# A change to a kernel

A Trainium2 kernel in raw Bass. Each change is traced through the code before it is run; then its result is given, and at the end why.

## The inputs

From the reference program:

~~~python
kernel_name = 'mk_seq_postln_d1_jaxref_r4_d4c86f'
_drawn_inputs = setup_inputs
def setup_inputs(seed: int=0):
    np.random.seed(seed)
    _w = jnp.asarray
    def _L0_attn_setup():
        import jax, jax.numpy as jnp
        import numpy as np
        B, T, D = (2, 512, 1024)
        H = 32
        HKV = 1
        HD = D // H
        key = jax.random.key(seed)
        ks = jax.random.split(key, 9)
        s = lambda fan_in: 1.0 / np.sqrt(fan_in)
        return {'x': jax.random.normal(ks[0], (B, T, D), dtype=jnp.float32), 'wq_w': jax.random.normal(ks[1], (H * HD, D), dtype=jnp.float32) * s(D), 'wq_b': jax.random.normal(ks[2], (H * HD,), dtype=jnp.float32) * 0.02, 'wk_w': jax.random.normal(ks[3], (HKV * HD, D), dtype=jnp.float32) * s(D), 'wk_b': jax.random.normal(ks[4], (HKV * HD,), dtype=jnp.float32) * 0.02, 'wv_w': jax.random.normal(ks[5], (HKV * HD, D), dtype=jnp.float32) * s(D), 'wv_b': jax.random.normal(ks[6], (HKV * HD,), dtype=jnp.float32) * 0.02, 'wo_w': jax.random.normal(ks[7], (D, H * HD), dtype=jnp.float32) * s(H * HD), 'wo_b': jax.random.normal(ks[8], (D,), dtype=jnp.float32) * 0.02}
    _L0_attn_in = _L0_attn_setup()
    def _L0_ffn_setup():
        import jax, jax.numpy as jnp
        import numpy as np
        FP8_MAX = 448.0
        EPS = 1e-12
        key = jax.random.key(seed)
        kx, kw = jax.random.split(key)
        x = jax.random.normal(kx, (8, 512, 1024), dtype=jnp.float32)
        weight = jax.random.normal(kw, (1024, 1024), dtype=jnp.float32) * 0.02
        return {'x': x, 'weight': weight}
    _L0_ffn_in = _L0_ffn_setup()
    _d = {'L0_attn_x': _L0_attn_in['x'], 'L0_attn_wq_w': _L0_attn_in['wq_w'], 'L0_attn_wq_b': _L0_attn_in['wq_b'], 'L0_attn_wk_w': _L0_attn_in['wk_w'], 'L0_attn_wk_b': _L0_attn_in['wk_b'], 'L0_attn_wv_w': _L0_attn_in['wv_w'], 'L0_attn_wv_b': _L0_attn_in['wv_b'], 'L0_attn_wo_w': _L0_attn_in['wo_w'], 'L0_attn_wo_b': _L0_attn_in['wo_b'], 'L0_ffn_weight': _L0_ffn_in['weight']}
    _x0 = _d['L0_attn_x']
    _d['L0_attn_x'] = jax.random.normal(jax.random.fold_in(jax.random.key(seed), 1), (2, 2048, 1024), dtype=_x0.dtype)
    del _x0
    return _d
def setup_inputs(seed=0):
    import zlib
    import numpy as np
    out = dict(_drawn_inputs(seed))
    spreads = {}
    factors = {'L0_attn_wq_b': 31.818, 'L0_attn_wk_b': 64.0, 'L0_attn_wo_b': 3.015}
    for name, (base, spread) in spreads.items():
        noise = np.random.default_rng([zlib.crc32(name.encode()), seed]).standard_normal(out[name].shape)
        drawn = base * np.exp(spread * noise) if base else spread * noise
        out[name] = jnp.asarray(drawn.astype(out[name].dtype))
    for name, factor in factors.items():
        out[name] = (out[name] * factor).astype(out[name].dtype)
    return out
~~~

## The kernel

This version passes the check below. Parts that the changes do not touch are left out, as marked.

~~~python
from contextlib import ExitStack
import concourse.bass as bass
from concourse import mybir
F32 = mybir.dt.float32
F32R = mybir.dt.float32r
BF16 = mybir.dt.bfloat16
I32 = mybir.dt.int32
ALU = mybir.AluOpType
ACT = mybir.ActivationFunctionType
AX = mybir.AxisListType
RMAX = bass.bass_isa.ReduceOp.max
P = 128
# ... lines 13 to 17 left out
def build(nc, x_t, x, w_qkv, b_qkv, w_o, b_o, w_f, out, B, T, H):
    D = x.shape[1]
    HD = D // H
    KT = D // P
    NB = 512
    TB = B * T // NB
    JB = T // NB
    QT = NB // P
    TT = T // P
    TILES = B * TT
    HG = P // HD
    G = H // HG
    MT = G + 1
# ... lines 31 to 39 left out
    NORMS = G // HG
    LN = 6
    LN2 = 6
    assert HG == 4 and NH == 2 and TB == KT and G == 2 * QT and JB % 2 == 0 and TT % 2 == 0 and TILES % 4 == 0
# ... lines 44 to 46 left out
    wf_sim_d = nc.dram_tensor("wf_sim_d", (P, KT, D), F32).ap()
    x1_d = nc.dram_tensor("x1_d", (TILES, P, D), F32).ap()
    x_tiles = x.rearrange("(n p) d -> n p d", p=P)
    x_pairs = x.rearrange("(n i p) d -> n i p d", i=2, p=P)
    xb_d = nc.dram_tensor("xb_d", (TILES, P, D), F32).ap()
    xb_pairs = xb_d.rearrange("(n i) p d -> n i p d", i=2)
    out_tiles = out.rearrange("(n p) d -> n p d", p=P)
    ctx = ExitStack()
    def sem(name):
        return ctx.enter_context(nc.semaphore(name))
    with ctx:
# ... lines 58 to 60 left out
        amax_x = sb("amax_x", [P, TILES])
        amax_w = sb("amax_w", [P, KT])
        small = sb("small", [P, 32])
# ... lines 64 to 71 left out
        with ExitStack() as s:
            w_hi = sb("w_hi", [P, MT, KT, P], F32R, s)
            w_lo = sb("w_lo", [P, G, KT, P], F32R, s)
# ... lines 75 to 79 left out
            xt_raw = sb("xt_raw", [P, KT, NB], F32, s)
            xt_hi = sb("xt_hi", [P, 2, KT, NB], F32R, s)
# ... lines 82 to 86 left out
            bias = sb("bias", [P, MT], F32, s)
# ... lines 88 to 91 left out
            wf_tile = sb("wf_tile", [P, D], F32, s)
# ... lines 93 to 95 left out
            bo = sb("bo", [P, D], F32, s)
            x_row = sb("x_row", [P, 2, D], F32, s)
            zeros = x_row[:, 1, 0:NB]
            k_square = kv_sum[:].bitcast(BF16).rearrange("p (a n) -> p a n", n=NB)
            xt_lo = (xt_lo0, xt_lo1)
            wo_stage = xt_raw[:].rearrange("p (s a) n -> p s (a n)", s=4)
# ... lines 102 to 142 left out
            x1 = sb("x1", [P, 4, D], F32, s)
        bank = ctx.enter_context(nc.psum_tensor("bank", [P, 8, 512], F32))
        Y_BANK, DEN_BANK, KV_BANK = 7, 6, 6
        consts = sem("consts")
        passed = sem("passed")
        w_in = [sem("w_in0"), sem("w_in1")]
# ... lines 149 to 155 stand in the diff
        qkv_done = sem("qkv_done")
        raw_ready = sem("raw_ready")
        kv_upper = sem("kv_upper")
        kv_added = sem("kv_added")
        kv_copies = sem("kv_copies")
        sq_ready = sem("sq_ready")
# ... lines 162 to 175 left out
        bound_steps = sem("bound_steps")
# ... lines 177 to 190 left out
        bo_in = sem("bo_in")
        fixed = sem("fixed")
        x_row_in = [sem("x_row_in0"), sem("x_row_in1")]
        x_row_added = sem("x_row_added")
        xb_sent = [sem("xb_sent0"), sem("xb_sent1")]
# ... lines 196 to 217 left out
        piece_clip = sem("piece_clip")
        piece_sent = sem("piece_sent")
# ... lines 220 to 250 left out
        for n in range(len(groups)):
            at = (begins[n] + lengths[n] + 2) // 2
            den_at.append(max(at, den_at[-1] + 2) if n else at)
        group_of_den = {at: n for n, at in enumerate(den_at[:-1])}
# ... lines 255 to 259 left out
        LAST_A, LAST_B = TILES - 2, TILES - 1
        LAST_GROUP = len(groups) - 1
        WF_ORDER = (6, 7, 4, 5, 0, 1, 2, 3)
        def places(q):
# ... lines 264 to 267 left out
            elif p == len(pairs) - 2:
# ... lines 269 to 273 left out
            return [base + at for at in names]
        def at_place(name):
            return {places(q)[name]: q for q in range(TILES) if places(q)[name] < STEPS}
# ... lines 277 to 280 left out
        for q in range(LAST_A):
            at = places(q)
            for half, first, last in ((0, at[HALF0], at[HALF0_END]), (1, at[HALF1], at[HALF1_END])):
                for place in range(first // 2, last // 2 + 1):
                    fillers.setdefault(place, []).append((q, half, place - first // 2, (last - first) // 2 + 1))
# ... lines 286 to 288 left out
        def key_tile(s):
            n, t = steps[s]
            b, i = tiles[groups[n][0]]
            return b * TT + (i if t == 0 else t - 1)
        def attended(n):
            q, u = groups[n]
# ... lines 295 to 300 stand in the diff
        def one(ap):
            return ap.rearrange("p a n -> p (a n)")
        def flat(ap):
            return ap.rearrange("p k n -> p (k n)")
        block = ctx.enter_context(nc.Block())
        @block.sync
        def _(sp):
            sp.dma_start(bias[:], b_qkv).then_inc(b_in, 16)
            def load_w(m):
                if m >= 2:
# ... lines 311 to 366 stand in the diff
                q, u = groups[n]
                b, i = tiles[q]
                return b * JB + i // QT, slice(u * H // 2, (u + 1) * H // 2), slice(i % QT * P, (i % QT + 1) * P)
            def load_queries(n):
                tb, heads, cols = part_of(n)
                for rows, src in ((0, q_hi_h), (HD, q_lo_h), (2 * HD, q_hi_h)):
                    sp.dma_start(q_st[n % 3][rows:rows + HD].bitcast(F32), src[tb, :, heads, cols]).then_inc(q_in[n % 3], 16)
            def load_maxima(n):
                tb, heads, cols = part_of(n)
                sp.dma_start(q_st[n % 3][SR:SM].bitcast(F32), max_d[:, tb, heads, cols]).then_inc(q_in[n % 3], 16)
            for s in part_sent:
# ... lines 378 to 390 stand in the diff
            sp.sem_inc(project_over, 1)
            needed = sp.value_load(flag[0:1, 0:1], min_val=0, max_val=1)
            with sp.If(needed == 1):
                q_hi_m = q_hi_d.rearrange("t (h p) n -> h p t n", p=HD)
                q_lo_m = q_lo_d.rearrange("t (h p) n -> h p t n", p=HD)
                for s in part_sent:
                    sp.wait_ge(s, 32 * (TB * G // 2 + 1))
                with sp.Fori(0, B) as b:
                    blocks = bass.ds(b * JB, JB)
                    with sp.Fori(0, H // 2) as hp:
                        for r in range(2):
                            n = b * H + r + hp * 2
                            head = bass.ds(hp * 2 + r, 1)
# ... lines 404 to 413 left out
            sp.wait_ge(q_zeroed, 1)
            sp.sem_inc(q_in[0], 16)
            load_queries(1)
            load_maxima(1)
            sp.wait_ge(wo_cut, KT)
# ... lines 419 to 425 stand in the diff
            def store_row(q):
                sp.wait_ge(scaled, q + 1)
                sp.dma_start(x1_d[tile_row(q)], res[:, q % 2]).then_inc(x1_sent[q % 2], 16)
            for s in range(STEPS):
                if s < STEPS:
# ... lines 431 to 435 left out
                if s in row_at:
# ... lines 437 to 440 left out
                    sp.dma_start(res[:, q % 2], xb_d[tile_row(q)]).then_inc(res_in[q % 2], 16)
# ... lines 442 to 455 left out
            sp.wait_ge(x1_sent[1], 16 * (TILES // 2 - 1))
            sp.wait_ge(measured, LAST_B - 1)
            sp.dma_start(res[:, LAST_B % 2], xb_d[tile_row(LAST_B)]).then_inc(res_in[LAST_B % 2], 16)
# ... lines 459 to 468 left out
            for i in range(2):
                sp.wait_ge(x1_sent[i], 16 * (TILES // 2))
            with sp.Fori(1, TILES // 4) as i:
                for r in range(4):
                    sp.wait_ge(f_read, i * 4 + r + 1)
                    sp.dma_start(x1[:, r], x1_d[bass.ds(i * 4 + r, 1)].rearrange("a p d -> p (a d)")).then_inc(x1_in[r], 16)
            for i in range(2):
                sp.wait_ge(y_sent[i], 16 * (TILES // 2 + 1))
        @block.gpsimd
        def _(pool):
            pool.sem_inc(xt_cut, 2)
# ... lines 480 to 506 left out
            def inverse_deviation(moments, done, before):
                wait_apart(pool, done, before + (NH + 1))
                nc.gpsimd.tensor_scalar(moments[:, 1:2], moments[:, 1:2], LN_EPS, None, ALU.add).then_inc(done, 1)
                wait_apart(pool, done, before + (NH + 2))
                nc.gpsimd.tensor_tensor(moments[:, 2:3], moments[:, 1:2], exponent[:], ALU.pow).then_inc(done, 1)
# ... lines 512 to 551 stand in the diff
                nc.gpsimd.tensor_copy(keys[0:SR, blocks], kv[0:SR, blocks]).then_inc(k_hi_cut, 1)
            nc.gpsimd.memset(keys[SR:SM].bitcast(F32), -1.0).then_inc(fixed, 1)
            nc.gpsimd.memset(q_st[0][SR:SM].bitcast(F32), 0.0).then_inc(q_zeroed, 1)
            pool.wait_ge(q_zeroed, 1)
            pool.wait_ge(fixed, FIXED)
# ... lines 557 to 573 left out
            def clip(i, r):
# ... lines 575 to 577 left out
                nc.gpsimd.tensor_scalar(x_sim[:, r % 2], x1[:, r % 4], small[:, 14:15], FP8_MAX, ALU.mult, ALU.min).then_inc(sim_ready, 1)
                wait_apart(pool, sim_ready, n * 2 + 1)
                nc.gpsimd.tensor_scalar(x_sim[:, r % 2], x_sim[:, r % 2], -FP8_MAX, None, ALU.max).then_inc(sim_ready, 1)
            with pool.Fori(0, TILES // 4 - 1) as i:
# ... lines 582 to 584 left out
            i = TILES // 4 - 1
# ... lines 586 to 590 left out
        def _(act):
            act.sem_inc(raw_ready, 2)
            act.sem_inc(sq_ready, 2)
            act.sem_inc(p_done, 2)
            act.sem_inc(pv_moved, 2)
            for s in part_sent:
# ... lines 597 to 610 stand in the diff
                rows = slice(m * P, (m + 1) * P)
                act.dma_start(q_hi_d[bass.ds(tb, 1), rows].rearrange("a p n -> p (a n)"), part_hi[:, m % 2].bitcast(F32)).then_inc(part_sent[m % 2], 16)
                act.dma_start(q_lo_d[bass.ds(tb, 1), rows].rearrange("a p n -> p (a n)"), part_lo[:, m % 2].bitcast(F32)).then_inc(part_sent[m % 2], 16)
            def add_bias(tb, m, at):
                act.wait_ge(qkv_done, tb * MT + (at + 1 + 2 * MT))
                if m == G:
                    nc.scalar.activation(kv_sum[:], bank[2 * HD:P, KV_BANK], ACT.Copy).then_inc(kv_upper, 1)
                    act.wait_ge(kv_added, tb + 1)
                    for c in range(3):
                        nc.scalar.activation(one(kv[c * HD:(c + 1) * HD, bass.ds(tb, 1)]), kv_sum[0:HD], ACT.Identity, bias=bias[0:HD, G:MT]).then_inc(kv_copies, 1)
                    nc.scalar.activation(one(kv[SR:P, bass.ds(tb, 1)]), kv_sum[HD:2 * HD], ACT.Identity, bias=bias[HD:2 * HD, G:MT]).then_inc(kv_copies, 1)
                    act.wait_ge(kv_copies, tb * 4 + 4)
                    act.sem_inc(raw_ready, 1)
                else:
                    u = tb * G + m
                    act.wait_ge(lo_cut, u + 1)
# ... lines 627 to 637 stand in the diff
                    act.wait_ge(k_norm_done, tb - 1)
                nc.scalar.activation(k_square[0:HD, tb % 2], kv[0:HD, tb], ACT.Square).then_inc(k_sq, 1)
            def upper_wo(k):
                act.wait_ge(wo_in[k % 4], 16 * (k // 4 + 1))
                nc.scalar.activation(wo_hi[:, k], wo_stage[:, k % 4], ACT.Copy).then_inc(wo_hi_cut, 1)
            act.wait_ge(fixed, FIXED - 1)
            add_bias(TB - 1, G, 0)
            for m in range(G):
# ... lines 646 to 652 left out
            send(TB - 1, G - 1)
            upper_wo(G - 1)
            act.wait_ge(flag_ready, 1)
            needed = act.value_load(flag[0:1, 0:1], min_val=0, max_val=1)
            with act.If(needed == 1):
                act.sem_inc(m_sent, 32 * JB)
                with act.Fori(0, B) as b:
                    with act.Fori(0, H) as h:
                        act.wait_ge(m_lo_cut, b * H + h + 2)
                        for c, part in ((0, max_hi), (1, max_lo)):
                            for j in range(JB):
                                act.dma_start(max_d[c].rearrange("t h (q p) -> (t h) q p", p=P)[bass.ds(b * (JB * H) + j * H + h, 1)].rearrange("a q p -> (a q) p"),
                                              part[j * QT:(j + 1) * QT].bitcast(F32)).then_inc(m_sent, 16)
            def move(n):
# ... lines 667 to 670 left out
                nc.scalar.activation(attended(n), bank[:, 4 + n % 2], ACT.Copy).then_inc(pv_moved, 1)
            def upper_attended(q):
                act.wait_ge(att_ready, last_group[q] + 3)
                act.wait_ge(y_done, max(2 * q - 2, 0))
                nc.scalar.activation(att_hi[q % 2][:], att[:, q % TILES_KEPT], ACT.Copy).then_inc(att_hi_cut, 1)
# ... lines 676 to 678 left out
            for s in range(STEPS):
# ... lines 680 to 685 left out
                for n in moved_at.get(s, []):
                    if n == 0:
                        for sent in part_sent:
                            act.wait_ge(sent, 32 * (TB * G // 2 + 1))
# ... lines 690 to 694 left out
            def upper_wf(k):
                act.wait_ge(wf_in[k], 16)
                nc.scalar.activation(wf_hi[:, k], wf[:, k], ACT.Copy).then_inc(wf_hi_cut, 1)
# ... lines 698 to 707 left out
            def upper(r, n):
                act.wait_ge(t_done, n + 3)
                act.wait_ge(f_done, n + 1)
                nc.scalar.activation(xs_hi[:, r % 2].rearrange("p k n -> p (k n)"),
                                     bank[:, 2 * (r % 2):2 * (r % 2) + 2].rearrange("p k n -> p (k n)"), ACT.Copy).then_inc(t_hi, 1)
            def store(r, n):
                act.wait_ge(ln2, n * LN2 + 6)
                act.dma_start(out_tiles[bass.ds(n, 1)].rearrange("a p d -> p (a d)"), y2[:, r % 2]).then_inc(y_sent[r % 2], 16)
            upper(0, 0)
            with act.Fori(0, TILES // 4 - 1) as i:
# ... lines 718 to 720 left out
            i = TILES // 4 - 1
# ... lines 722 to 726 left out
        def _(dve):
# ... lines 728 to 732 left out
            def normalise(z, moments, done, before):
                dve.wait_ge(done, before + (NH + 3))
                nc.vector.tensor_scalar(z, z, moments[:, 0:1], moments[:, 2:3], ALU.subtract, ALU.mult).then_inc(done, 1)
            dve.sem_inc(wf_tile_read, 1)
            dve.sem_inc(norm_read, 2)
            dve.sem_inc(lo_cut, 2)
            dve.sem_inc(acc_done, SLOTS)
            dve.sem_inc(att_ready, 2)
            dve.sem_inc(t_lo, 2)
            dve.sem_inc(f_read, 4)
            dve.wait_ge(consts, 6)
            nc.vector.tensor_reduce(r_lower[:], ident[:].rearrange("p (a s i) -> p a s i", s=2, i=REPS // 2)[:, :, 1], AX.XY, ALU.add).then_inc(lower_rows, 1)
# ... lines 745 to 758 stand in the diff
                if m < G:
# ... lines 760 to 765 stand in the diff
            def measure_tile(k):
# ... lines 767 to 777 stand in the diff
                nc.vector.tensor_copy(part_hi[:, m % 2], raw[:, m % 2]).then_inc(hi_cut, 1)
                dve.wait_ge(hi_cut, u + 1)
# ... lines 780 to 799 stand in the diff
                dve.wait_ge(bound_steps, 3)
                nc.vector.reciprocal(small[:, 17:18], small[:, 13:14]).then_inc(bound_steps, 1)
# ... lines 802 to 819 stand in the diff
                nc.vector.reduce_sum(centre[0:SR, b:b + 1], centre_part[0:SR, b * JB:(b + 1) * JB], AX.X).then_inc(k_summed, 1)
                dve.wait_ge(k_summed, TB + 2 * b + 1)
                nc.vector.tensor_scalar(centre[0:SR, b:b + 1], centre[0:SR, b:b + 1], 1.0 / T, None, ALU.mult).then_inc(k_summed, 1)
                dve.wait_ge(k_summed, TB + 2 * b + 2)
                nc.vector.tensor_scalar(keys, keys, centre[0:SR, b:b + 1], None, ALU.subtract).then_inc(centred, 1)
            def lower_keys(pair):
                blocks = slice(2 * pair, 2 * pair + 2)
                dve.wait_ge(k_hi_cut, pair + 1)
                nc.vector.tensor_tensor(keys[2 * HD:SR, blocks], kv[2 * HD:SR, blocks], keys[2 * HD:SR, blocks].bitcast(F32), ALU.subtract).then_inc(k_lo_cut, 1)
            def key_norm(tb):
                dve.wait_ge(k_norm_done, tb + 1)
                nc.vector.reduce_max(norms[0:HD, tb, NORMS:NORMS + 1], bank[0:HD, 6 + tb % 2], AX.X).then_inc(k_norm_read, 1)
            def lower_wo(k):
                dve.wait_ge(wo_hi_cut, k + 1)
                nc.vector.tensor_tensor(wo_lo[:, k], wo_stage[:, k % 4], wo_hi[:, k].bitcast(F32), ALU.subtract).then_inc(wo_cut, 1)
# ... lines 835 to 841 stand in the diff
                    centre_keys(m)
                if m == 2:
                    dve.wait_ge(v_turned, 1)
                    nc.vector.tensor_copy(v_t[:].rearrange("p t q d -> p (t q d)"), bank[:, 4:6].rearrange("p a n -> p (a n)")).then_inc(v_copied, 1)
                if 3 <= m < 7:
# ... lines 847 to 850 left out
            nc.vector.tensor_reduce(small[0:HD, 1:2], one(norms[0:HD, :, NORMS:NORMS + 1]), AX.X, ALU.max).then_inc(bound_steps, 1)
            norm(TB - 1, 1)
            dve.wait_ge(norm_read, TB * NORMS + 2)
            nc.vector.tensor_reduce(small[:, 0:1], norms[:, :, 0:NORMS], AX.XY, ALU.max).then_inc(bound_steps, 1)
            dve.wait_ge(maxima_turned, 1)
            nc.vector.tensor_reduce(small[0:1, 3:5], bank[0:1, 5, 0:2 * P].rearrange("p (a n) -> p a n", n=P), AX.X, ALU.max).then_inc(bound_steps, 1)
            dve.wait_ge(bound_steps, 8)
            nc.vector.tensor_tensor(small[0:1, 6:7], small[0:1, 3:4], small[0:1, 4:5], ALU.mult).then_inc(bound_steps, 1)
            dve.wait_ge(bound_steps, 9)
            nc.vector.tensor_scalar(flag[0:1], small[0:1, 6:7], SAFE_NORMS, None, ALU.is_gt).then_inc(flag_ready, 1)
            lower_wo(G - 2)
# ... lines 862 to 866 left out
            with dve.If(needed == 1):
                dve.sem_inc(m_s_read, 2)
                dve.sem_inc(m_lo_cut, 1)
                dve.wait_ge(project_over, 1)
                with dve.Fori(0, B) as b:
                    with dve.Fori(0, H) as h:
                        n = b * H + h
                        for q in range(TT):
                            scores = bank[:, 4 * (q % 2):4 * (q % 2) + 4].rearrange("p a n -> p (a n)")[:, 0:(q + 1) * P]
                            dve.wait_ge(m_s_done, n * TT + (q + 1))
                            nc.vector.reduce_max(row_max[:, q:q + 1], scores, AX.X).then_inc(m_s_read, 1)
# ... lines 878 to 881 left out
                        nc.vector.tensor_tensor(max_lo[:], bank[0:TT, 0, 0:P], max_hi[:].bitcast(F32), ALU.subtract).then_inc(m_lo_cut, 1)
            def invert(n):
# ... lines 884 to 888 left out
                nc.vector.scalar_tensor_tensor(out=r_parts[:], in0=r_hi[:].bitcast(F32), scalar=r_lower[:], in1=r_den[:], op0=ALU.mult, op1=ALU.add).then_inc(den_read, 1)
# ... lines 890 to 893 left out
            def add_residual(q, half):
                cols = slice(half * 512, (half + 1) * 512)
                dve.wait_ge(y_done, 2 * q + half + 1)
                dve.wait_ge(res_in[q % 2], 16 * (q // 2 + 1))
                nc.vector.tensor_tensor(res[:, q % 2, cols], bank[:, y_bank(q, half)], res[:, q % 2, cols], ALU.add).then_inc(y_read, 1)
            def largest(q):
                dve.wait_ge(scaled, q + 1)
                nc.vector.tensor_reduce(amax_x[:, q:q + 1], res[:, q % 2], AX.X, ALU.max, apply_absolute_value=True).then_inc(measured, 1)
            def lower_attended(q):
                dve.wait_ge(att_hi_cut, q + 1)
                nc.vector.tensor_tensor(att_lo[q % 2][:], att[:, q % TILES_KEPT], att_hi[q % 2][:].bitcast(F32), ALU.subtract).then_inc(att_cut, 1)
            for s in range(STEPS):
                if s < STEPS:
# ... lines 907 to 913 left out
                    elif t == 1:
                        dve.wait_ge(masked, 2 * n + 2)
                        dve.wait_ge(p_done, 2 * s + 4)
                        nc.vector.tensor_tensor(acc[:, n % 2], prob[:, (s - 1) % SLOTS], new, ALU.add).then_inc(acc_done, 2)
                    elif t > 1:
                        dve.wait_ge(p_done, 2 * s + 4)
                        dve.wait_ge(acc_done, s + SLOTS)
                        nc.vector.tensor_tensor(acc[:, n % 2], acc[:, n % 2], new, ALU.add).then_inc(acc_done, 1)
# ... lines 922 to 937 left out
            def lower_wf(i):
                k = WF_ORDER[i]
                dve.wait_ge(wf_hi_cut, i + 1)
                nc.vector.tensor_tensor(wf_lo[:, k], wf[:, k], wf_hi[:, k].bitcast(F32), ALU.subtract).then_inc(wf_cut, 1)
# ... lines 942 to 963 left out
            dve.wait_ge(measured, TILES)
            nc.vector.tensor_reduce(small[:, 8:9], amax_x[:], AX.X, ALU.max).then_inc(scale_steps, 1)
            dve.wait_ge(g_turned, 1)
            nc.vector.reduce_max(small[0:1, 9:10], bank[0:1, 2, 0:P], AX.X).then_inc(scale_steps, 1)
            dve.wait_ge(g_all, 1)
            nc.vector.tensor_scalar(small[:, 12:13], bank[:, 3, 0:1], SCALE_EPS, None, ALU.max).then_inc(scale_steps, 1)
            dve.wait_ge(scale_steps, 3)
            nc.vector.reciprocal(small[:, 16:17], small[:, 12:13]).then_inc(scale_steps, 1)
            dve.wait_ge(scale_steps, 4)
            nc.vector.tensor_scalar(small[:, 14:15], small[:, 16:17], FP8_MAX, None, ALU.mult).then_inc(scale_steps, 1)
            dve.wait_ge(scale_steps, 5)
            dve.wait_ge(x1_in[0], 16)
            nc.vector.tensor_scalar(x_sim[:, 0], x1[:, 0], small[:, 14:15], FP8_MAX, ALU.mult, ALU.min).then_inc(sim_ready, 1)
            dve.wait_ge(sim_ready, 1)
            nc.vector.tensor_scalar(x_sim[:, 0], x_sim[:, 0], -FP8_MAX, None, ALU.max).then_inc(sim_ready, 1)
            nc.vector.tensor_tensor(small[:, 18:19], small[:, 14:15], small[:, 15:16], ALU.mult).then_inc(scale_steps, 1)
            dve.wait_ge(scale_steps, 6)
            nc.vector.reciprocal(small[:, 19:20], small[:, 18:19]).then_inc(scale_steps, 1)
            dve.wait_ge(x1_in[1], 16)
            nc.vector.tensor_scalar(x_sim[:, 1], x1[:, 1], small[:, 14:15], FP8_MAX, ALU.mult, ALU.min).then_inc(sim_ready, 1)
            dve.wait_ge(sim_ready, 3)
            nc.vector.tensor_scalar(x_sim[:, 1], x_sim[:, 1], -FP8_MAX, None, ALU.max).then_inc(sim_ready, 1)
            def lower(r, n):
                dve.wait_ge(t_hi, n + 1)
                dve.wait_ge(f_done, n + 1)
                nc.vector.tensor_tensor(xs_lo[:, r % 2].rearrange("p k n -> p (k n)"),
                                        bank[:, 2 * (r % 2):2 * (r % 2) + 2].rearrange("p k n -> p (k n)"),
                                        xs_hi[:, r % 2].rearrange("p k n -> p (k n)").bitcast(F32), ALU.subtract).then_inc(t_lo, 1)
            def finish(i, r, n):
# ... lines 993 to 996 left out
                nc.vector.scalar_tensor_tensor(out=z, in0=bank[:, 4 + 2 * s:4 + 2 * s + NH].rearrange("p a n -> p (a n)"), scalar=small[:, 19:20],
                                               in1=x1[:, r], op0=ALU.mult, op1=ALU.add).then_inc(f_read, 1)
# ... lines 999 to 1002 left out
            with dve.Fori(0, TILES // 4 - 1) as i:
# ... lines 1004 to 1006 left out
            i = TILES // 4 - 1
# ... lines 1008 to 1012 left out
        def _(pe):
            THREE = ((0, 0), (1, 0), (0, 1))
            pe.sem_inc(qkv_done, 2 * MT)
            pe.sem_inc(norm_done, 2)
            pe.sem_inc(s_done, 1)
            pe.sem_inc(pv_done, SLOTS)
            pe.sem_inc(den_done, 2)
            pe.sem_inc(t_done, 2)
            pe.sem_inc(f_done, 2)
            pe.wait_ge(consts, 8 + HG)
            def norm(tb, i):
                pe.wait_ge(sq_ready, tb * G + (HG * i + HG + 2))
                pe.wait_ge(norm_read, tb * NORMS + (i + 1))
                for j in range(HG):
                    last = nc.tensor.matmul(bank[j * HD:(j + 1) * HD, 2 + i], head_sum[:], sq[:, j], start=True, stop=True, skip_group_check=True)
                last.then_inc(norm_done, 1)
            def project_keys(tb, r):
                pe.wait_ge(w_cut, MT)
                pe.wait_ge(raw_ready, tb * MT + 2)
                pe.wait_ge(xt_cut, tb * 2 + 4)
                for k in range(KT):
                    nc.tensor.matmul(bank[:, KV_BANK], w_hi[:, G, k], xt_hi[:, r, k], start=(k == 0), stop=False, skip_group_check=True)
# ... lines 1035 to 1059 stand in the diff
            def turn_values():
                pe.wait_ge(raw_ready, (TB - 1) * MT + 3)
                for tt in range(TILES):
                    tb, q = tt // QT, tt % QT
                    last = nc.tensor.transpose(bank[:, 4 + tt // (TILES // 2), tt % (TILES // 2) * HD:(tt % (TILES // 2) + 1) * HD],
                                               kv[SR:P, tb, q * P:(q + 1) * P], ident[SR:P, SR:P])
# ... lines 1066 to 1072 left out
            for m in range(G):
                project(TB - 1, 1, m)
                if m == HG:
                    norm(TB - 1, 0)
# ... lines 1077 to 1081 left out
            norm(TB - 1, 1)
            pe.wait_ge(v_copied, 1)
            pe.wait_ge(bound_steps, 7)
            for c in range(2):
                last = nc.tensor.transpose(bank[0:1, 5, c * P:(c + 1) * P], small[:, c:c + 1], ident[:])
# ... lines 1087 to 1089 left out
            with pe.If(needed == 1):
                pe.sem_inc(m_turned, 2)
                with pe.Fori(0, B) as b:
                    with pe.Fori(0, H // 2) as hp:
                        for r in range(2):
                            n = b * H + r + hp * 2
                            pe.wait_ge(m_q_in[r], b * (48 * H // 2) + hp * 48 + 48)
                            for q in range(TT):
# ... lines 1098 to 1101 left out
                                for c in range(q // 4 + 1):
# ... lines 1103 to 1105 left out
                                    nc.tensor.matmul(dst[:, 0:width], queries, one(keys[0:SR, bass.ds(b * JB + c, 1), 0:width]), start=True, stop=not own)
# ... lines 1107 to 1114 left out
            def half_projection(q, half, part, parts):
                todo = [(k, a, c) for k in range(KT) for a, c in THREE]
                cols = slice(half * 512, (half + 1) * 512)
# ... lines 1118 to 1123 left out
                for at in range(len(todo) * part // parts, len(todo) * (part + 1) // parts):
                    k, a, c = todo[at]
                    last = nc.tensor.matmul(dst, (att_hi, att_lo)[a][q % 2][:, k], (wo_hi, wo_lo)[c][:, k, cols],
                                            start=(at == 0), stop=(at == len(todo) - 1), skip_group_check=True)
# ... lines 1128 to 1164 left out
            def between(u):
# ... lines 1166 to 1169 left out
                for q, half, part, parts in fillers.get(u, []):
# ... lines 1171 to 1193 left out
            def product(r, n):
                pe.wait_ge(t_lo, n + 3)
                pe.wait_ge(f_read, n + 3)
                for h in range(NH):
                    cols = slice(h * 512, (h + 1) * 512)
# ... lines 1199 to 1203 left out
            pe.wait_ge(y_read, 2 * TILES)
            pe.wait_ge(scale_steps, 1)
            nc.tensor.transpose(bank[0:1, 2, 0:P], small[:, 8:9], ident[:]).then_inc(g_turned, 1)
            pe.wait_ge(ones_set, 1)
            pe.wait_ge(scale_steps, 2)
            nc.tensor.matmul(bank[:, 3, 0:1], r_hi[0:1].bitcast(F32), small[0:1, 9:10], start=True, stop=True).then_inc(g_all, 1)
            pe.wait_ge(wf_cut, KT)
            turn(0, 0)
            with pe.Fori(0, TILES // 4 - 1) as i:
# ... lines 1213 to 1215 left out
            i = TILES // 4 - 1
# ... lines 1217 to 1222 left out
def kernel(L0_attn_x, L0_attn_wq_w, L0_attn_wq_b, L0_attn_wk_w, L0_attn_wk_b, L0_attn_wv_w, L0_attn_wv_b,
# ... lines 1224 to 1228 left out
    B, T, D = x.shape
# ... lines 1230 to 1232 left out
    flat = x.reshape(B * T, D)
    blocks = flat.reshape(-1, 512, kt, P).transpose(0, 3, 2, 1)
    w_qkv = np.concatenate([np.asarray(w) for w in (L0_attn_wq_w, L0_attn_wk_w, L0_attn_wv_w, L0_attn_wk_w, L0_attn_wv_w)]).T
    b_qkv = np.concatenate([np.asarray(w) for w in (L0_attn_wq_b, L0_attn_wk_b, L0_attn_wv_b, L0_attn_wk_b, L0_attn_wv_b)])
    arrays = {
        "x_t": np.ascontiguousarray(blocks),
        "x": flat,
# ... lines 1240 to 1243 left out
        "w_f": by_partition(np.asarray(L0_ffn_weight)),
# ... lines 1245 to 1251 left out
~~~

## The check

Each version is built for the chip and then run in the instruction-level simulator with its race detector on. The run must end, and the outputs must be finite and agree with the reference within bounds. A version can fail by a data race, a semaphore race, a deadlock, NaN or inf, wrong values, a read of memory that it has not written, or a refusal by the build. The simulator fills memory that was never written with NaN and refuses most reads of bytes that still belong to an earlier tile. The race detector takes semaphore waits and drains, with what follows from them, as order. Queue order serves between TensorE's matmuls and transposes, except in the row-tile case below; on another engine it does not order a compute instruction's write after an earlier compute instruction's read, whatever the distance. It also counts as data races, when nothing orders them, two engines on one PSUM bank and 32-partition quadrant, reads included; two matmuls from different row tiles of one tiling mode into one bank and quadrant; and two Pool instructions in which different Q7 cores both read or both write the same 16 partitions, the cores being counted from each operand's start partition. A wait on an engine's compute instruction covers its earlier compute instructions. Most reads of SBUF or PSUM bytes last written under another tensor's name are refused, padding included.

## Change 1, to the kernel above

~~~diff
--- before.py
+++ after.py
@@ -149,7 +149,8 @@
         w_hi_cut, w_cut = sem("w_hi_cut"), sem("w_cut")
         b_in = sem("b_in")
         zeros_sent = sem("zeros_sent")
-        xt_in = sem("xt_in")
+        xt0_in, xt0_hi, xt0_cut = sem("xt0_in"), sem("xt0_hi"), sem("xt0_cut")
+        xt_in = [sem("xt_in0"), sem("xt_in1")]
         xt_hi_cut, xt_cut = sem("xt_hi_cut"), sem("xt_cut")
         wf_tile_in = sem("wf_tile_in")
         wf_tile_read = sem("wf_tile_read")
@@ -295,6 +296,19 @@
             return flat(att[:, q % TILES_KEPT, u * HG:(u + 1) * HG])
         def y_bank(q, half):
             return {(LAST_A, 1): 0, (LAST_B, 0): 1, (LAST_B, 1): 2}.get((q, half), Y_BANK)
+        def half_at(b, m):
+            if b == 0:
+                return {5: 0, 7: 1}.get(m)
+            return {1: 0, 4: 1}.get(m) if b < TB - 1 else None
+        def row_at_unit(b, m):
+            if b == TB - 1:
+                return {0: TILES - 2, 1: TILES - 1}.get(m)
+            return (b - 1) * 5 + (2, 3, 5, 6, 7).index(m) if b >= 1 and m in (2, 3, 5, 6, 7) else None
+        def tile_use(b, m):
+            if b >= TB // 2:
+                return KT + (b - TB // 2) * 2 + (2, 6).index(m) if m in (2, 6) else None
+            use = (b - 1) * 3 + m // 3
+            return use if b >= 1 and m % 3 == 0 and use < KT else None
         def wait_apart(eng, semaphore, value):
             eng.wait_ge(semaphore, value)
             eng.sem_inc(passed, 1)
@@ -311,56 +325,53 @@
                     sp.wait_ge(w_cut, m - 1)
                 sp.dma_start(w_stage[:, m % 2], w_qkv[:, m]).then_inc(w_in[m % 2], 16)
             load_w(0)
-            for half in range(2):
+            for quarter in range(4):
+                k = slice(quarter * KT // 4, (quarter + 1) * KT // 4)
+                sp.dma_start(xt_raw[:, k], x_t[0, :, k]).then_inc(xt0_in, 16)
+                if quarter >= 1:
+                    sp.wait_ge(xt0_in, 16 * quarter)
+            def load_x(tb, half):
                 k = slice(half * KT // 2, (half + 1) * KT // 2)
-                sp.dma_start(xt_raw[:, k], x_t[0, :, k]).then_inc(xt_in, 16)
-                sp.wait_ge(xt_in, 16 * (half + 1))
+                sp.wait_ge(xt_cut, tb * 2 + (half + 1))
+                sp.dma_start(xt_raw[:, k], x_t[tb, :, k]).then_inc(xt_in[half], 16)
             for m in range(1, MT):
                 load_w(m)
+                if m == 6:
+                    load_x(1, 0)
+                    load_x(1, 1)
             sp.dma_start(wf_tile[:], w_f[:, 0]).then_inc(wf_tile_in, 16)
             sp.dma_start(bo[:], b_o).then_inc(bo_in, 16)
             sp.wait_ge(zeros_sent, 32 * H * TB // P)
-            def add_bias_rows(pair):
-                for i in range(2):
-                    sp.wait_ge(xb_sent[i], pair * 16 + 16)
-                    sp.dma_start(x_row[:, i], x_pairs[bass.ds(pair, 1), i].rearrange("a p d -> p (a d)")).then_inc(x_row_in[i], 16)
-                for i in range(2):
-                    sp.wait_ge(x_row_added, pair * 2 + (i + 1))
-                    sp.dma_start(xb_pairs[bass.ds(pair, 1), i].rearrange("a p d -> p (a d)"), x_row[:, i]).then_inc(xb_sent[i], 16)
-            def load_tile(k):
-                sp.wait_ge(wf_tile_read, k + 1)
-                sp.dma_start(wf_tile[:], one(w_f[:, bass.ds(k, 1)])).then_inc(wf_tile_in, 16)
-            def store_piece(k):
-                sp.wait_ge(wf_tile_read, k + (KT + 2))
-                sp.dma_start(one(wf_sim_d[:, bass.ds(k, 1)]), wf_tile[:]).then_inc(piece_sent, 16)
-            def load_piece(k):
-                wait_apart(sp, piece_sent, k * 16)
-                sp.dma_start(wf_tile[:], one(w_f[:, bass.ds(k, 1)])).then_inc(wf_tile_in, 16)
-            def load_x(tb, half):
-                k = slice(half * KT // 2, (half + 1) * KT // 2)
-                sp.wait_ge(xt_cut, tb * 2 + (half + 1))
-                sp.dma_start(xt_raw[:, k], x_t[bass.ds(tb, 1), :, k].rearrange("a p k n -> p (a k) n")).then_inc(xt_in, 16)
-                wait_apart(sp, xt_in, tb * 32 + 16 * (half + 1))
-                add_bias_rows(tb * 2 + (half - 2))
-            with sp.Fori(1, KT // 2) as tb:
-                for half in range(2):
-                    load_x(tb, half)
-                    load_tile(tb * 2 + (half - 1))
-            load_x(KT // 2, 0)
-            load_tile(KT - 1)
-            load_x(KT // 2, 1)
-            sp.wait_ge(wf_tile_read, KT + 1)
-            sp.dma_start(wf_tile[:], w_f[:, 0]).then_inc(wf_tile_in, 16)
-            with sp.Fori(KT // 2 + 1, TB) as tb:
-                for half in range(2):
-                    load_x(tb, half)
-                    store_piece(tb * 2 + (half - 2 - KT))
-                    load_piece(tb * 2 + (half - 1 - KT))
-            for pair in range(TILES // 2 - 2, TILES // 2):
-                add_bias_rows(pair)
+            def load_row(r):
+                sp.dma_start(x_row[:, r % 2], x_tiles[r]).then_inc(x_row_in[r % 2], 16)
+            def next_row(r):
+                sp.wait_ge(x_row_added, r + 1)
+                sp.dma_start(xb_d[r], x_row[:, r % 2]).then_inc(xb_sent[r % 2], 16)
+                if r + 2 < TILES:
+                    sp.wait_ge(xb_sent[r % 2], 16 * (r // 2 + 1))
+                    load_row(r + 2)
+            def next_tile(use):
+                sp.wait_ge(wf_tile_read, use + 2)
+                if use >= KT:
+                    sp.dma_start(wf_sim_d[:, use - KT], wf_tile[:]).then_inc(piece_sent, 16)
+                    sp.wait_ge(piece_sent, 16 * (use - KT + 1))
+                if use + 1 < 2 * KT:
+                    sp.dma_start(wf_tile[:], w_f[:, (use + 1) % KT]).then_inc(wf_tile_in, 16)
+            load_row(0)
+            load_row(1)
+            for b in range(TB - 1):
+                for m in range(G):
+                    if half_at(b, m) is not None and b + 2 < TB:
+                        load_x(b + 2, half_at(b, m))
+                    if row_at_unit(b, m) is not None:
+                        next_row(row_at_unit(b, m))
+                    if tile_use(b, m) is not None:
+                        next_tile(tile_use(b, m))
             sp.wait_ge(xt_cut, 2 * TB + 2)
             for k in range(4):
                 sp.dma_start(wo_stage[:, k], w_o[:, k]).then_inc(wo_in[k], 16)
+            next_row(TILES - 2)
+            next_row(TILES - 1)
             q_hi_h = q_hi_d.rearrange("t (h p) n -> t p h n", p=HD)
             q_lo_h = q_lo_d.rearrange("t (h p) n -> t p h n", p=HD)
             def part_of(n):
@@ -378,13 +389,11 @@
                 sp.wait_ge(s, 32 * (JB * G // 2 + 1))
             sp.wait_ge(qkv_done, (TB + 1) * MT)
             load_queries(0)
-            store_piece(KT - 2)
-            load_piece(KT - 1)
+            next_tile(2 * KT - 2)
             for k in range(4, KT):
-                if k == KT - 1:
-                    store_piece(KT - 1)
                 sp.wait_ge(wo_cut, k - 3)
                 sp.dma_start(wo_stage[:, k % 4], w_o[:, k]).then_inc(wo_in[k % 4], 16)
+            next_tile(2 * KT - 1)
             sp.wait_ge(zeros_sent, 32 * H * TB // P)
             sp.wait_ge(flag_ready, 1)
             sp.wait_ge(qkv_done, (TB + 2) * MT)
@@ -419,7 +428,7 @@
             load_queries(2)
             load_maxima(2)
             for i in range(2):
-                sp.wait_ge(xb_sent[i], 16 * (TILES // 2 + 1))
+                sp.wait_ge(xb_sent[i], 16 * (TILES // 2))
             sp.wait_ge(piece_sent, 16 * KT)
             def load_wf(k):
                 sp.dma_start(wf[:, k], wf_sim_d[:, k]).then_inc(wf_in[k], 16)
@@ -512,40 +521,8 @@
             def shift_of(moments, done, before):
                 wait_apart(pool, done, before + (NH + 3))
                 nc.gpsimd.tensor_scalar(moments[:, 3:4], moments[:, 0:1], moments[:, 2:3], -1.0, ALU.mult, ALU.mult).then_inc(done, 1)
-            def add_bias_row(pair, i):
-                wait_apart(pool, x_row_in[i], pair * 16 + 16)
-                nc.gpsimd.tensor_tensor(x_row[:, i], x_row[:, i], bo[:], ALU.add).then_inc(x_row_added, 1)
-            def cut_x(i, r):
-                tb = i * 2 + r
-                wait_apart(pool, qkv_done, tb * MT + MT)
-                if r == 1:
-                    pool.wait_ge(w_cut, MT)
-                for half in range(2):
-                    k = slice(half * KT // 2, (half + 1) * KT // 2)
-                    u = tb * 2 + half
-                    wait_apart(pool, xt_in, u * 16 + 16)
-                    nc.gpsimd.tensor_copy(xt_hi[:, r, k], xt_raw[:, k]).then_inc(xt_hi_cut, 1)
-                    pool.wait_ge(xt_hi_cut, u + 1)
-                    nc.gpsimd.tensor_tensor(xt_lo[r][:, k], xt_raw[:, k], xt_hi[:, r, k].bitcast(F32), ALU.subtract).then_inc(xt_cut, 1)
-                    for j in range(2):
-                        add_bias_row(tb * 2 + (half - 2), j)
-            for i in range(2):
-                pool.sem_inc(xb_sent[i], 16)
-            pool.wait_ge(bo_in, 16)
-            cut_x(0, 1)
-            with pool.Fori(1, TB // 4) as i:
-                for r in range(2):
-                    cut_x(i, r)
-            cut_x(TB // 4, 0)
             pool.wait_ge(bound_steps, 2)
             nc.gpsimd.partition_all_reduce(small[:, 5:6], small[:, 2:3], P, RMAX).then_inc(bound_all, 1)
-            cut_x(TB // 4, 1)
-            with pool.Fori(TB // 4 + 1, TB // 2) as i:
-                for r in range(2):
-                    cut_x(i, r)
-            for pair in range(TILES // 2 - 2, TILES // 2):
-                for i in range(2):
-                    add_bias_row(pair, i)
             for pair in range(TB // 2):
                 blocks = slice(2 * pair, 2 * pair + 2)
                 pool.wait_ge(k_sq, 2 * pair + 2)
@@ -597,14 +574,14 @@
                 act.sem_inc(s, 32)
             for s in y_sent:
                 act.sem_inc(s, 16)
+            for quarter in range(4):
+                k = slice(quarter * KT // 4, (quarter + 1) * KT // 4)
+                act.wait_ge(xt0_in, 16 * (quarter + 1))
+                nc.scalar.activation(flat(xt_hi[:, 0, k]), flat(xt_raw[:, k]), ACT.Copy).then_inc(xt0_hi, 1)
             act.wait_ge(consts, 5)
             for c in range(2):
                 for i in range(TB * H // P):
                     act.dma_start(max_d[c].rearrange("t h n -> (t h) n")[i * P:(i + 1) * P], zeros).then_inc(zeros_sent, 16)
-            for half in range(2):
-                k = slice(half * KT // 2, (half + 1) * KT // 2)
-                act.wait_ge(xt_in, 16 * (half + 1))
-                nc.scalar.activation(flat(xt_hi[:, 0, k]), flat(xt_raw[:, k]), ACT.Copy).then_inc(xt_hi_cut, 1)
             act.wait_ge(b_in, 16)
             def send(tb, m):
                 act.wait_ge(lo_cut, tb * G + (m + 3))
@@ -627,11 +604,17 @@
                     nc.scalar.activation(raw[:, m % 2], bank[:, m % 2], ACT.Identity, bias=bias[:, m:m + 1]).then_inc(raw_ready, 1)
                     act.wait_ge(norm_done, tb * NORMS + (m // HG + 2))
                     nc.scalar.activation(sq[:, m % HG], bank[:, m % 2], ACT.Square, bias=bias[:, m:m + 1]).then_inc(sq_ready, 1)
-            with act.Fori(0, TB - 1) as tb:
+            def upper_x(tb, half):
+                k = slice(half * KT // 2, (half + 1) * KT // 2)
+                act.wait_ge(xt_in[half], 16 * tb)
+                nc.scalar.activation(flat(xt_hi[:, tb % 2, k]), flat(xt_raw[:, k]), ACT.Copy).then_inc(xt_hi_cut, 1)
+            for tb in range(TB - 1):
                 for m in range(MT):
                     add_bias(tb, m, m)
                     if m >= 1:
                         send(tb, m - 1)
+                    if half_at(tb, m + 1) is not None:
+                        upper_x(tb + 1, half_at(tb, m + 1))
             def square_keys(tb):
                 act.wait_ge(centred, tb // JB + 1)
                 if tb >= 2:
@@ -745,14 +728,7 @@
             dve.wait_ge(lower_rows, 1)
             nc.vector.tensor_scalar(r_lower[:], r_lower[:], -1.0, None, ALU.mult).then_inc(lower_rows, 1)
             nc.vector.memset(small[:, 0:3], 0.0).then_inc(bound_steps, 1)
-            def lower_x(half):
-                k = slice(half * KT // 2, (half + 1) * KT // 2)
-                dve.wait_ge(xt_hi_cut, half + 1)
-                nc.vector.tensor_tensor(xt_lo[0][:, k], xt_raw[:, k], xt_hi[:, 0, k].bitcast(F32), ALU.subtract).then_inc(xt_cut, 1)
-            for m in range(MT):
-                if m == 1:
-                    lower_x(0)
-                    lower_x(1)
+            def cut_weight(m):
                 dve.wait_ge(w_in[m % 2], 16 * (m // 2 + 1))
                 nc.vector.tensor_copy(w_hi[:, m], w_stage[:, m % 2]).then_inc(w_hi_cut, 1)
                 dve.wait_ge(w_hi_cut, m + 1)
@@ -760,6 +736,24 @@
                     nc.vector.tensor_tensor(w_lo[:, m], w_stage[:, m % 2], w_hi[:, m].bitcast(F32), ALU.subtract).then_inc(w_cut, 1)
                 else:
                     nc.vector.tensor_tensor(w_hi[:, m, :, 2 * HD:P], w_stage[:, m % 2, :, 2 * HD:P], w_hi[:, m, :, 0:2 * HD].bitcast(F32), ALU.subtract).then_inc(w_cut, 1)
+            cut_weight(0)
+            for quarter in range(4):
+                k = slice(quarter * KT // 4, (quarter + 1) * KT // 4)
+                dve.wait_ge(xt0_hi, quarter + 1)
+                nc.vector.tensor_tensor(xt_lo[0][:, k], xt_raw[:, k], xt_hi[:, 0, k].bitcast(F32), ALU.subtract).then_inc(xt0_cut, 1)
+                if quarter % 2 == 1:
+                    dve.wait_ge(xt0_cut, quarter + 1)
+                    dve.sem_inc(xt_cut, 1)
+            for m in range(1, 4):
+                cut_weight(m)
+            def lower_x(tb, half):
+                k = slice(half * KT // 2, (half + 1) * KT // 2)
+                dve.wait_ge(xt_hi_cut, (tb - 1) * 2 + half + 1)
+                nc.vector.tensor_tensor(xt_lo[tb % 2][:, k], xt_raw[:, k], xt_hi[:, tb % 2, k].bitcast(F32), ALU.subtract).then_inc(xt_cut, 1)
+            def add_bias_row(r):
+                dve.wait_ge(bo_in, 16)
+                dve.wait_ge(x_row_in[r % 2], 16 * (r // 2 + 1))
+                nc.vector.tensor_tensor(x_row[:, r % 2], x_row[:, r % 2], bo[:], ALU.add).then_inc(x_row_added, 1)
             def norm(tb, i):
                 dve.wait_ge(norm_done, tb * NORMS + (i + 3))
                 nc.vector.reduce_max(norms[:, bass.ds(tb, 1), i:i + 1].rearrange("p a b -> p (a b)"), bank[:, 2 + i], AX.X).then_inc(norm_read, 1)
@@ -767,11 +761,11 @@
                 dve.wait_ge(wf_tile_in, k * 16 + 16)
                 nc.vector.tensor_reduce(amax_w[:, bass.ds(k, 1)], wf_tile[:], AX.X, ALU.max, apply_absolute_value=True).then_inc(wf_tile_read, 1)
             def clip_tile(k):
-                wait_apart(dve, wf_tile_in, k * 16 + 16)
+                dve.wait_ge(wf_tile_in, k * 16 + 16)
                 nc.vector.tensor_scalar(wf_tile[:], wf_tile[:], small[:, 15:16], FP8_MAX, ALU.mult, ALU.min).then_inc(piece_clip, 1)
-                wait_apart(dve, piece_clip, k + (1 - KT))
+                dve.wait_ge(piece_clip, k + (1 - KT))
                 nc.vector.tensor_scalar(wf_tile[:], wf_tile[:], -FP8_MAX, None, ALU.max).then_inc(wf_tile_read, 1)
-            def cut_queries(tb, m, at, use_tile):
+            def cut_queries(tb, m, at):
                 u = tb * G + m
                 dve.wait_ge(raw_ready, tb * MT + (at + 3))
                 dve.wait_ge(part_sent[m % 2], tb * (16 * G) + 32 * (m // 2 + 1))
@@ -780,20 +774,18 @@
                 nc.vector.tensor_tensor(part_lo[:, m % 2], raw[:, m % 2], part_hi[:, m % 2].bitcast(F32), ALU.subtract).then_inc(lo_cut, 1)
                 if m == HG + 1:
                     norm(tb, 0)
-                if m in (1, 5):
-                    use_tile(tb * 2 + m // 5)
+                if half_at(tb, m) is not None:
+                    lower_x(tb + 1, half_at(tb, m))
+                if row_at_unit(tb, m) is not None:
+                    add_bias_row(row_at_unit(tb, m))
+                if tile_use(tb, m) is not None:
+                    (clip_tile if tile_use(tb, m) >= KT else measure_tile)(tile_use(tb, m))
             def add_lower_keys(tb):
                 dve.wait_ge(kv_upper, tb + 1)
                 nc.vector.tensor_tensor(kv_sum[:], bank[0:2 * HD, KV_BANK], kv_sum[:], ALU.add).then_inc(kv_added, 1)
             def sum_keys(tb, at):
                 dve.wait_ge(raw_ready, tb * MT + (at + 3))
                 nc.vector.reduce_sum(centre_part[0:SR, bass.ds(tb, 1)], one(kv[0:SR, bass.ds(tb, 1)]), AX.X).then_inc(k_summed, 1)
-            def block_work(tb, use_tile):
-                for m in range(G):
-                    cut_queries(tb, m, m, use_tile)
-                norm(tb, 1)
-                add_lower_keys(tb)
-                sum_keys(tb, G)
             def weight_scale():
                 dve.wait_ge(bound_all, 1)
                 nc.vector.tensor_scalar(small[:, 13:14], small[:, 5:6], SCALE_EPS, None, ALU.max).then_inc(bound_steps, 1)
@@ -802,18 +794,20 @@
                 dve.wait_ge(bound_steps, 4)
                 nc.vector.tensor_scalar(small[:, 15:16], small[:, 17:18], FP8_MAX, None, ALU.mult).then_inc(bound_steps, 1)
                 dve.wait_ge(bound_steps, 5)
-            def first_clips(k):
-                if k == KT:
-                    weight_scale()
-                clip_tile(k)
-            with dve.Fori(0, TB // 2) as tb:
-                block_work(tb, measure_tile)
-            dve.wait_ge(wf_tile_read, KT + 1)
-            dve.wait_ge(bound_steps, 1)
-            nc.vector.tensor_reduce(small[:, 2:3], amax_w[:], AX.X, ALU.max).then_inc(bound_steps, 1)
-            block_work(TB // 2, first_clips)
-            with dve.Fori(TB // 2 + 1, TB - 1) as tb:
-                block_work(tb, clip_tile)
+            for tb in range(TB - 1):
+                for m in range(G):
+                    if tb == 0 and m + 4 < MT:
+                        cut_weight(m + 4)
+                    cut_queries(tb, m, m)
+                    if (tb, m) == (3, 4):
+                        dve.wait_ge(wf_tile_read, KT + 1)
+                        dve.wait_ge(bound_steps, 1)
+                        nc.vector.tensor_reduce(small[:, 2:3], amax_w[:], AX.X, ALU.max).then_inc(bound_steps, 1)
+                    if (tb, m) == (4, 0):
+                        weight_scale()
+                norm(tb, 1)
+                add_lower_keys(tb)
+                sum_keys(tb, G)
             def centre_keys(b):
                 keys = kv[0:SR, b * JB:(b + 1) * JB]
                 dve.wait_ge(k_summed, TB + 2 * b)
@@ -835,7 +829,7 @@
             add_lower_keys(TB - 1)
             sum_keys(TB - 1, 0)
             for m in range(G):
-                cut_queries(TB - 1, m, m + 1, clip_tile)
+                cut_queries(TB - 1, m, m + 1)
                 if m >= 2:
                     lower_wo(m - 2)
                 if m < 2:
@@ -1035,25 +1029,29 @@
                 for k in range(KT):
                     last = nc.tensor.matmul(bank[0:2 * HD, KV_BANK], w_hi[:, G, k, 0:2 * HD], xt_lo[r][:, k], start=False, stop=(k == KT - 1), skip_group_check=True)
                 last.then_inc(qkv_done, 1)
-            def project(tb, r, m):
+            def project(tb, r, m, first=False):
                 pe.wait_ge(w_cut, m + 1)
                 pe.wait_ge(sq_ready, tb * G + (m + 1))
                 dst = bank[:, m % 2]
                 for k in range(KT):
-                    if k % (KT // 2) == 0:
+                    if first and k % 2 == 0:
+                        pe.wait_ge(xt0_cut, k // 2 + 1)
+                    elif not first and k % (KT // 2) == 0:
                         pe.wait_ge(xt_cut, tb * 2 + (2 + k // (KT // 2) + 1))
                     for a, c in THREE:
                         last = nc.tensor.matmul(dst, (w_hi, w_lo)[a][:, m, k], (xt_hi[:, r], xt_lo[r])[c][:, k],
                                                 start=(k == 0 and a == c == 0), stop=(k == KT - 1 and c == 1))
                 last.then_inc(qkv_done, 1)
-            def project_block(tb, r):
+            def project_block(tb, r, first=False):
                 for m in range(G):
-                    project(tb, r, m)
+                    project(tb, r, m, first and m == 0)
                     if m == HG:
                         norm(tb, 0)
                 project_keys(tb, r)
                 norm(tb, 1)
-            with pe.Fori(0, TB // 2 - 1) as i:
+            project_block(0, 0, first=True)
+            project_block(1, 1)
+            with pe.Fori(1, TB // 2 - 1) as i:
                 for r in range(2):
                     project_block(i * 2 + r, r)
             project_block(TB - 2, 0)
~~~

### Trace

1. Diff in order.
- `xt_in` becomes a pair; `xt0_in`, `xt0_hi`, `xt0_cut` are new.
- Helpers `half_at`, `row_at_unit`, `tile_use` place work by (block, unit).
- SP loads block 0 of `xt_raw` in four quarters on `xt0_in`, and its block loop is unrolled, with `next_row` and `next_tile`.
- The SP tail moves the last rows and tiles. The `xb_sent` target drops by 16.
- Pool loses `cut_x` and `add_bias_row`.
- ACT cuts the quarters first, then `upper_x` per half.
- DVE gains `cut_weight`, `lower_x` and `add_bias_row`, with its loops unrolled.
- PE waits on `xt0_cut` for the first unit.

2. Sizes: D=1024, H=32, HD=32, KT=8, TB=8, G=8, MT=9, JB=4, TILES=32, HG=4.

3. Quarter loads: each quarter issues `sp.dma_start(xt_raw[:, k], x_t[0, :, k]).then_inc(xt0_in, 16)`, and `if quarter >= 1: sp.wait_ge(xt0_in, 16 * quarter)` follows. By trips: quarter 0 issues and waits for nothing. Quarter 1 issues, then waits for 16. Quarter 2 issues, then waits for 32. Quarter 3 issues, then waits for 48. At the wait for 16, quarters 0 and 1 are therefore both in flight on one semaphore.

4. Consumer: ACT does `act.wait_ge(xt0_in, 16 * (quarter + 1))` and then reads that quarter of `xt_raw`. Is 16 reached only by quarter 0? No wait stands between the two issues, so quarter 1's increment can arrive first, or each can give part. The Trainium skill's DMA page says that completion on an issuing engine is not FIFO, and that when two DMAs in flight share one semaphore, a wait for the earlier one can pass on the later one's increments; it asks for one semaphore per in-flight slot. The removed code waited for `16 * (half + 1)` straight after each issue, which kept one DMA in flight. The new lag of one quarter removes that.

5. Does a later line repair it? At the wait for 32, quarters 0 to 2 are issued, so 32 can come from any two of them. At 48, any three of four can serve. Only ACT's wait for 64 is unambiguous. No other semaphore separates the quarters. ACT's `xt0_hi` and DVE's `xt0_cut` come after the ambiguous waits. So three of the four waits can be met by different increments. On such an order ACT would also read a quarter not yet landed, but the ambiguous wait is the root. This stays open.

6. Later loads: `load_x(tb, half)` waits for `xt_cut >= tb*2 + half + 1`. Pool gives 2. DVE adds one after quarters 1 and 3, then one per `lower_x`. For (1,0) the wait is 3, the first half of block 0 cut. For (2,1) it is 6, half 1 of block 1 cut, which DVE does at (0,7), where `half_at(0,7)=1`. For (7,1) it is 16, cut at (5,4). DVE's third increment needs `load_x(1, ...)`, so Pool's 2 must be in the count. Each `xt_in[half]` has one DMA in flight. Closed by the `xt_cut` wait.

7. Can `upper_x` overwrite `xt_hi` that PE still reads? Block tb+1 goes to slot (tb+1)%2, last used by block tb-1. At tb=1, m=0, ACT has waited for `qkv_done >= 9 + 1 + 18`, a projection of block 1, which covers all PE work of block 0. At tb=6 the same wait covers block 5. DVE follows through `xt_hi_cut`: (7,1) waits for 14, the fourteenth `upper_x`. Closed.

8. The removed Pool line `pool.wait_ge(w_cut, MT)` went with the first cut into slot 1. The allocation of `xt_lo1` and `w_stage` is left out, so any sharing cannot be settled fully. On DVE the last weight cut, 8, is issued at (0,4). `lower_x(1,0)` comes at (0,5) after `dve.wait_ge(hi_cut, u + 1)` on a copy issued later than that cut, and a wait on an engine's compute instruction covers its earlier compute instructions. So for `xt_lo1` the order holds.

9. Do the weights stall? Cuts 0 to 3 come before block 0, and cuts 4 to 8 at units 0 to 4. `load_w(6)` waits for `w_cut >= 5`, met by cut 4 at (0,0). PE unit 4 waits for 5, also met there. `load_x(1,0)` after `load_w(6)` needs only block 0's cut. No cycle shows.

10. Rows: DVE adds rows 0 to 4 in block 1, 25 to 29 in block 6, and 30 and 31 in block 7. `load_row(r + 2)` follows `wait_ge(xb_sent[r % 2], 16 * (r // 2 + 1))`, so a slot is not refilled early. Each parity sends 16 rows, giving 256, which is the new `16 * (TILES // 2)`. `zeros`, which lies in `x_row[:, 1]`, is covered by the `zeros_sent` wait for 64 before `load_row(1)`.

11. Tiles: uses 0 to 7 fall at units 0, 3 and 6 of blocks 1 and 2 and at units 0 and 3 of block 3. The `(3, 4)` reduction waits for `wf_tile_read >= 9`, which is 1 + 8. Uses 8 to 15 fall at units 2 and 6 of blocks 4 to 7. `weight_scale` comes at (4,0), before clip 8. Each piece store is waited for in full before the refill. `next_tile(14)` loads use 15 before DVE's clip at (7,6). The `wo_cut` waits up to 4 need `lower_wo(3)` at m=5. No deadlock follows.

12. Forecast: the later halves, rows and tiles keep one DMA per semaphore and slot, and their counts agree. The `xt0_in` waits for 16, 32 and 48 do not: two or more unordered DMA increments can meet them, on every run, at the start of the kernel. A semaphore race is expected first, with a data race on `xt_raw` as its consequence.

Verdict before the run: it fails with a semaphore race (chance of passing: 12 in 100).

### Result

The version failed with a semaphore race.

~~~text
SemaphoreRace: SP (I-57) waits for semaphore $108 xt0_in >= 16, which can be met by SP (I-54) (incremented it to 16) and also by SP (I-55) (incremented it to 32): on hardware the wait may pass after either.
~~~

## Trying a fix

Steps 3 to 5 found it: SP's `xt0_in` wait for 16 (I-57) can be met by quarter 0 (I-54) or quarter 1 (I-55). Two semaphores, taken in turn, separate the two loads in flight; SP and ACT must both wait by parity.

~~~diff
--- before.py
+++ after.py
@@ -150,5 +150,6 @@
         b_in = sem("b_in")
         zeros_sent = sem("zeros_sent")
-        xt0_in, xt0_hi, xt0_cut = sem("xt0_in"), sem("xt0_hi"), sem("xt0_cut")
+        xt0_in = [sem("xt0_in0"), sem("xt0_in1")]
+        xt0_hi, xt0_cut = sem("xt0_hi"), sem("xt0_cut")
         xt_in = [sem("xt_in0"), sem("xt_in1")]
         xt_hi_cut, xt_cut = sem("xt_hi_cut"), sem("xt_cut")
@@ -328,7 +329,7 @@
             for quarter in range(4):
                 k = slice(quarter * KT // 4, (quarter + 1) * KT // 4)
-                sp.dma_start(xt_raw[:, k], x_t[0, :, k]).then_inc(xt0_in, 16)
+                sp.dma_start(xt_raw[:, k], x_t[0, :, k]).then_inc(xt0_in[quarter % 2], 16)
                 if quarter >= 1:
-                    sp.wait_ge(xt0_in, 16 * quarter)
+                    sp.wait_ge(xt0_in[(quarter - 1) % 2], 16 * ((quarter - 1) // 2 + 1))
             def load_x(tb, half):
                 k = slice(half * KT // 2, (half + 1) * KT // 2)
@@ -577,5 +578,5 @@
             for quarter in range(4):
                 k = slice(quarter * KT // 4, (quarter + 1) * KT // 4)
-                act.wait_ge(xt0_in, 16 * (quarter + 1))
+                act.wait_ge(xt0_in[quarter % 2], 16 * (quarter // 2 + 1))
                 nc.scalar.activation(flat(xt_hi[:, 0, k]), flat(xt_raw[:, k]), ACT.Copy).then_inc(xt0_hi, 1)
             act.wait_ge(consts, 5)
~~~

Quarter 2 is issued after SP has waited for quarter 0's 16, and quarter 3 after quarter 1's, so each semaphore has one load in flight. ACT's waits for 16, 16, 32 and 32 each name one load. The lag of one quarter stays. One more semaphore is used, which likely fits. The remaining risk is a fault in the unrolled rows, tiles or block loads that the early stop hid; the printed counts for them agree. Chance of passing: 86 in 100.

The patched version passed the check.

The run confirms that parity removes the reported race and that no second fault stood behind it for the checker; the patched version was not run on a chip. It cures the fault: every wait on `xt0_in` now has one load that can complete its count. The quarter loads and SP's lag of one quarter stay, so no part of the change is given up; one semaphore is added. The four edits were tested only together.

## Why change 1 failed

The rule, from the Trainium skill's DMA page: completions of DMAs in flight are unordered, so a count below their full total on a semaphore that two of them increment does not say which one landed.

Before the change, `sp.wait_ge(xt_in, 16 * (half + 1))` directly after each issue kept one DMA in flight.

A chip would be exposed as well: the page records stale reads on trn2 from this pattern, and ACT's copy into `xt_hi` could take a quarter of `xt_raw` not yet landed. That was not run here.

The trace in hindsight. Steps 3 to 5 decided it, and they hold. The message confirms the ambiguous wait for 16; those for 32 and 48 rest on the same arithmetic and were not reported. Step 1 is inexact where it says that DVE gains `lower_x`: DVE already had a `lower_x(half)` for block 0, and the change extends it to the later blocks, whose cuts Pool made before.

Step 8 left open any sharing with `w_stage`, which rests on left-out lines. The patched version leaves the lines of steps 6 to 11 unchanged, so its pass settles their doubts for the checker.

To carry over. When a change splits one load into several DMAs or moves a wait later than the next issue, count how many DMAs are in flight on each semaphore at each wait; with more than one, a target below the full total does not say which has landed.
